# A change to a kernel

A Trainium2 kernel in Tile for eight cores. Each change is traced through the code before it is run; then its result is given, and at the end why.

## The inputs

From the reference program:

~~~python
kernel_name = 'mk_seq_postln_d1_jaxref_r8_38e36b'
~~~

The reference program's inputs, by name, type and shape, before any split over the cores:

~~~text
L0_attn_x: bfloat16 [32, 256, 128]
L0_attn_in_proj_w: bfloat16 [512, 128]
L0_attn_in_proj_b: bfloat16 [512]
L0_attn_conv_w: bfloat16 [256, 1, 4]
L0_attn_conv_b: bfloat16 [256]
L0_attn_A_log: bfloat16 [256, 16]
L0_attn_B_param: bfloat16 [256, 16]
L0_attn_C_param: bfloat16 [256, 16]
L0_attn_log_dt: bfloat16 [256]
L0_attn_out_proj_w: bfloat16 [128, 256]
L0_attn_out_proj_b: bfloat16 [128]
L0_ffn_shared_w1: bfloat16 [256, 128]
L0_ffn_shared_w2: bfloat16 [128, 256]
L0_ffn_expert_w1: bfloat16 [8, 256, 128]
L0_ffn_expert_w2: bfloat16 [8, 128, 256]
L0_ffn_router_w: bfloat16 [8, 128]
L0_ffn_ln_gamma: bfloat16 [128]
L0_ffn_ln_beta: bfloat16 [128]
~~~

## The kernel

This version passes the check below. Parts that the changes do not touch are left out, as marked.

~~~python
import concourse.bass as bass
from concourse import mybir
from concourse.libnrt import PhysicalAddress, get_dma_mask_from_physical, logical_to_physical_core_id
from concourse.masks import make_identity
BF = mybir.dt.bfloat16
F32 = mybir.dt.float32
ALU = mybir.AluOpType
ACTF = mybir.ActivationFunctionType
AX = mybir.AxisListType.X
PSUM = bass.MemoryType.PSUM
SHARD = ("core_a", "core_b", "hbm")
EPS = 1e-5
def input_shard_spec():
    return {
        "L0_attn_x": (SHARD, None, None),
        "L0_attn_A_log": (SHARD, None),
        "L0_attn_B_param": (SHARD, None),
        "L0_attn_C_param": (SHARD, None),
        "L0_attn_log_dt": (SHARD,),
        "L0_ffn_expert_w1": (SHARD, None, None),
        "L0_ffn_expert_w2": (SHARD, None, None),
    }
def kernel(tc, ins, outs):
    nc = tc.nc
    with (
        tc.sbuf_pool(name="cst", bufs=1) as cp,
        tc.sbuf_pool(name="wk", bufs=2) as wk,
        tc.tile_pool(name="psz", bufs=3, space=PSUM) as psz,
        tc.tile_pool(name="psa", bufs=2, space=PSUM) as psa,
        tc.tile_pool(name="psm", bufs=2, space=PSUM) as psm,
        tc.manual_schedule(),
        nc.allow_non_contiguous_dma(reason="small parameter vectors, toeplitz reads"),
    ):
        _body(tc, nc, ins, outs[0], cp, wk, psz, psa, psm)
def _body(tc, nc, ins, out, cp, wk, psz, psa, psm):
    A = {k.replace("L0_attn_", "").replace("L0_ffn_", ""): v for k, v in ins.items()}
    def sb(shape, dt, name):
        return cp.tile(shape, dt, name=name)
    EWall = sb([128, 8, 4, 128], BF, "EWall")
    U = [sb([128, 1024], BF, f"U{c}") for c in range(2)]
# ... lines 41 to 51 left out
    wq = sb([128, 2, 4, 128], BF, "wq")
# ... lines 53 to 57 left out
    ident = sb([128, 128], BF, "ident")
# ... lines 59 to 63 left out
    tri = sb([128, 64], BF, "tri")
# ... lines 65 to 74 left out
    C = [dict() for _ in chunks]
    H = [dict(), dict()]
    ph, phw = {}, {}
    def evac(b, eng):
        (nc.scalar.copy if eng == "act" else nc.vector.tensor_copy)(
            hc[:, 2 * b:2 * b + 2].rearrange("p t d -> p (t d)"), prv[b][:])
    def stats_act(b):
        for t in range(2):
            sq = wk.tile([128, 128], BF, name="sqa", tag="sqa")
            nc.scalar.activation(sq[:], prv[b][:, 128 * t:128 * t + 128], ACTF.Square, scale=128 ** -0.5,
                                 accum_out=mv[:, 2 * b + t:2 * b + t + 1])
    E1 = EPS * EPS / (1 + EPS)
    def stats(b):
        for t in range(2):
            sq = wk.tile([128, 128], BF, name="sq", tag="sq")
            p = hc[:, 2 * b + t, :]
            nc.vector.tensor_tensor_reduce(sq[:], p, p, 1.0 / 128, 0.0, ALU.mult, ALU.add, mv[:, 2 * b + t:2 * b + t + 1])
    def spow(b, nb):
        r = slice(2 * b, 2 * b + 2 * nb)
        nc.gpsimd.tensor_scalar(s[:, r], mv[:, r], E1, None, ALU.add)
        nc.gpsimd.tensor_tensor(s[:, r], s[:, r], mhalf[:, 0:2 * nb], ALU.pow)
    def s1pow():
        nc.gpsimd.tensor_scalar(s1[:], mv[:], EPS, None, ALU.add)
        nc.gpsimd.tensor_tensor(s1[:], s1[:], mhalf[:], ALU.pow)
    dgs = {}
    def ln1_dg(b):
        for t in (2 * b, 2 * b + 1):
            dgs[t] = wk.tile([128, 128], BF, name="dg", tag="dg", bufs=8)
            nc.vector.tensor_scalar(dgs[t][:], ident[:], s[:, t:t + 1], None, ALU.mult)
    def ln1_mm(b):
        if b == 1:
            t_ = [psm.tile([128, 128], F32, name="ph", tag="m"), psa.tile([128, 128], F32, name="ph", tag="r", bufs=2)]
            ph[b] = [x[:] for x in t_]
        else:
            t_ = psm.tile([128, 2, 128], F32, name="ph", tag="m")
            ph[b] = [t_[:, 0, :], t_[:, 1, :]]
            phw[b] = t_[:].rearrange("p t k -> p (t k)")
        for i in range(2):
            nc.tensor.matmul(ph[b][i], hc[:, 2 * b + i, :], dgs[2 * b + i][:], start=True, stop=True)
    hT = [sb([128, 512], BF, f"hT{h}") for h in range(2)]
    def ln1_hT(b, eng):
        dst = hT[b // 2][:, 256 * (b % 2):256 * (b % 2) + 256]
        for d, src in [(dst, phw[b])] if b in phw else [(dst[:, 128 * i:128 * i + 128], ph[b][i]) for i in range(2)]:
            if eng == "act":
                nc.scalar.activation(d, src, ACTF.Identity, bias=gbf[:, 1:2], scale=gbf[:, 0:1])
            else:
                nc.vector.tensor_scalar(d, src, gbf[:, 0:1], gbf[:, 1:2], ALU.mult, ALU.add)
    def logits(h):
        d = H[h]
        d["pl"] = psm.tile([128, 4, 8], F32, name="pl", tag="m")
        for t in range(4):
            nc.tensor.matmul(d["pl"][:, t, :], hT[h][:, t * 128:(t + 1) * 128], rwT[:], start=True, stop=True)
    def route_a(h):
        d = H[h]
        lm = sb([128, 4], F32, f"lm{h}")
        nc.vector.tensor_reduce(lm[:], d["pl"][:], AX, ALU.max)
        nc.vector.tensor_tensor(dl[:, 4 * h:4 * h + 4], d["pl"][:], lm[:].unsqueeze(2).broadcast_to([128, 4, 8]), ALU.subtract)
    def route_b(h):
        d = H[h]
        vv = sb([128, 4, 8], F32, f"vv{h}")
        d["v"] = sb([128, 4], BF, f"v{h}")
        nc.vector.scalar_tensor_tensor(vv[:], dl[:, 4 * h:4 * h + 4], 0.0, vidx[:], ALU.is_ge, ALU.mult)
        nc.vector.tensor_reduce(d["v"][:], vv[:], AX, ALU.max)
    def spread_mm(h):
        d = H[h]
        if h == 0:
            d["pv"] = [psa.tile([128, 256], F32, name="pv", tag="r", bufs=2), psz.tile([128, 256], F32, name="pv", tag="z")]
        else:
            d["pv"] = [psm.tile([128, 256], F32, name="pv", tag="m") for _ in range(2)]
        for t in range(4):
            nc.tensor.matmul(d["pv"][t // 2][:, (t % 2) * 128:(t % 2) * 128 + 128],
                             d["v"][:, t:t + 1].broadcast_to([128, 128]), ident[:], start=True, stop=True)
    vb = [sb([128, 512], BF, f"vb{h}") for h in range(2)]
    def spread(h, engs="da"):
        for i in range(2):
            (nc.vector.tensor_copy if engs[i] == "d" else nc.scalar.copy)(vb[h][:, 256 * i:256 * i + 256],
                                                                         H[h]["pv"][i][:])
# ... lines 152 to 159 left out
    def gate_a():
        nc.scalar.activation(th[:], dl[:], ACTF.Tanh, scale=-0.5)
        nc.gpsimd.tensor_scalar(den[:], th[:], 1.0, None, ALU.add)
        nc.gpsimd.tensor_scalar(th[:], th[:], -1.0, 1.0, ALU.mult, ALU.add)
    def gate_b():
        nc.vector.reciprocal(den[:], den[:])
        nc.gpsimd.tensor_tensor(th[:], th[:], den[:], ALU.mult)
    def gate_c():
        nc.vector.tensor_reduce(gs[:], th[:], AX, ALU.add)
        nc.gpsimd.tensor_tensor(xg[:], gs[:], s1[:], ALU.mult)
        for t in range(8):
            nc.gpsimd.tensor_scalar(x1g[:, t, :], hc[:, t, :], xg[:, t:t + 1], None, ALU.mult)
            if t == 3:
                nc.gpsimd.tensor_tensor(ge[:], gs[:], gs[:], ALU.mult)
                nc.gpsimd.tensor_scalar(ge[:], ge[:], EPS, None, ALU.mult)
    def mix(h, ts):
        for t in ts:
            nc.vector.scalar_tensor_tensor(sx[:, 4 * h + t, :], H[h]["pS"][:, t, :], gs[:, 4 * h + t:4 * h + t + 1],
                                           x1g[:, 4 * h + t, :], ALU.mult, ALU.add)
    def mix_mm(c):
        b0, nb = chunks[c]
        if c == 2:
            for t in range(2):
                nc.tensor.matmul(C[c]["pRt"][t][:], ident[:], sx[:, 2 * b0 + t, :], start=False, stop=False)
            return
        nc.tensor.matmul(C[c]["pR"][:].rearrange("p t k -> p (t k)"), ident[:],
                         sx[:, 2 * b0:2 * b0 + 2 * nb].rearrange("p t k -> p (t k)"), start=False, stop=False)
    def final_a(c):
# ... lines 188 to 199 left out
        nc.gpsimd.tensor_tensor(d["rs"][:], d["rs"][:], mhalf[:, 0:n], ALU.pow)
    def final_b(c, t, eng):
        d = C[c]
        if eng == "act":
            nc.scalar.mul(d["OUT"][:, t, :], d["pR"][:, t, :], d["rs"][:, t:t + 1])
        else:
            nc.vector.tensor_scalar(d["OUT"][:, t, :], d["pR"][:, t, :], d["rs"][:, t:t + 1], None, ALU.mult)
    def final_last():
# ... lines 208 to 219 left out
        nc.scalar.mul(d["OUT"][:, 0, :], d["pRt"][0][:], sd[:, 0:1])
        nc.vector.tensor_scalar(d["OUT"][:, 1, :], d["pRt"][1][:], sd[:, 1:2], None, ALU.mult)
    ov = out.rearrange("(r b) (p t) d -> b p r (t d)", b=4, t=2)
    def send(c, i):
# ... lines 224 to 226 left out
        for arm in tc.SwitchCoreId([mybir.EngineType.Pool, mybir.EngineType.SP]):
            rank = arm.logical % 8
            phys = [logical_to_physical_core_id(arm.logical - rank + r, arm.node_id_4) for r in range(8)]
            if rank:
                to = PhysicalAddress.from_phys(phys[0], node_id=arm.node_id_4)
                co.remote_dma(got[:, rank], src, remote_sem=co.sems[b], pid=to.pnc, routing_id=to.rid,
                              dma_engine_mask=get_dma_mask_from_physical(arm.pa.phys, phys[0]))
            else:
                if b == 0:
                    co.wait_entry_barrier(synchronizes=[OUTg[0][:]])
                inc = sum(bin(get_dma_mask_from_physical(phys[r], phys[0])).count("1") for r in range(1, 8))
                nc.sync.dma_start(out=ov[b][:, 0], in_=src)
                co.wait_inc(co.sems[b], inc, acquire=[OUTg[b][:]])
                nc.sync.dma_start(out=ov[b][:, 1:8], in_=got[:, 1:8])
    if True:
# ... lines 242 to 245 left out
        nc.gpsimd.dma_start(out=ldt[:], in_=A["log_dt"].rearrange("(h g r) -> g r h", h=2, g=4))
        def kload(eng, i, name):
            src = A[name].rearrange("(h g r) n -> g r h n", h=2, g=4)
            eng.dma_start(out=kpar[:, i, :].rearrange("g (r h n) -> g r h n", r=4, h=2), in_=src)
        kload(nc.scalar, 0, "A_log")
        nc.scalar.dma_start(out=cw[:].rearrange("p c t -> p (c t)"),
                            in_=A["conv_w"].rearrange("(p c) o t -> p (c o t)", c=2))
        nc.sync.dma_start(out=wx[:, 0].rearrange("p c k -> p (c k)"),
                            in_=ipw[0:256, :].rearrange("(p c) k -> p (c k)", c=2))
        make_identity(nc, ident[:])
        nc.gpsimd.iota(tau[:], [[1, 64]], base=0, channel_multiplier=0, allow_small_or_imprecise_dtypes=True)
        nc.gpsimd.memset(xT[:, :, 0:3], 0.0)
        cctx = tc.collective(replica_groups=[list(range(8))], sems=5,
                             shared_outs=[EWall[:], U[0][:], U[1][:], Yr[0][:], Yr[1][:]])
        with cctx as cc:
            nc.sync.dma_start(out=ib[:], in_=A["in_proj_b"][0:256].rearrange("(p c) -> p c", c=2))
# ... lines 262 to 269 left out
            nc.vector.tensor_copy(kpar[:, 3, :].rearrange("g (c n) -> g c n", n=16),
                                  ldt[:].unsqueeze(2).broadcast_to([4, 8, 16]))
            opb = sb([128, 8, 4, 32], BF, "opb")
            b2 = sb([128, 8], F32, "b2")
            nc.sync.dma_start(out=wx[:, 1], in_=ipw[256:512, :].rearrange("(c p) k -> p c k", c=2))
            for o, (n1, n2) in enumerate((("expert_w1", "expert_w2"), ("shared_w1", "shared_w2"))):
                w1 = A[n1]
                w2 = A[n2]
                if o == 0:
                    w1 = w1.rearrange("e f d -> (e f) d")
                    w2 = w2.rearrange("e f d -> (e f) d")
                nc.sync.dma_start(out=wq[:, o, 0:2, :], in_=w1.rearrange("(h p) d -> p h d", h=2))
                nc.sync.dma_start(out=wq[:, o, 2:4, :].rearrange("p h d -> p (h d)"), in_=w2[:, :])
                if o == 0:
                    nc.sync.dma_start(out=opw[:], in_=A["out_proj_w"][:, :])
# ... lines 285 to 291 left out
            def warmup(n, cols=512):
                pwm = psa.tile([128, 512], F32, name="pwm", tag="r", bufs=2)
                for _ in range(n):
                    nc.tensor.matmul(pwm[:, 0:cols], warm[:, 0:128], warm[:, 0:cols], start=True, stop=True)
            warmup(32, 96)
            kp2 = psm.tile([128, 4, 4], BF, name="kp2", tag="m")
            for i in (0, 3):
                nc.tensor.transpose(kp2[:, i, :], kpar[:, i, :], ident[0:4, 0:4])
            rate = sb([128, 4], F32, "rate")
            edt = sb([128, 4], F32, "edt")
            wgt = sb([128, 4], F32, "wgt")
            idh = ident[:].rearrange("p (r h a) -> p h r a", r=8, h=2)
            idm = sb([128, 2, 64], BF, "idm")
            nc.gpsimd.tensor_copy(idm[:].rearrange("p h (r a) -> p h r a", r=8), idh)
            kps = sb([128, 4, 4], F32, "kps")
            nc.vector.tensor_reduce(hm2[:], kmask[:].rearrange("p r h -> p h r"), AX, ALU.add)
            nc.vector.tensor_copy(kps[:, 0::3, :], kp2[:, 0::3, :])
            nc.vector.tensor_tensor(rate[:], kps[:, 0, :], kps[:, 3, :], ALU.add)
            nc.scalar.activation(rate[:], rate[:], ACTF.Exp)
            nc.scalar.activation(edt[:], kps[:, 3, :], ACTF.Exp)
            kE = sb([128, 4, 256], BF, "kE")
            kF = sb([128, 4, 64], F32, "kF")
            kx = sb([128, 4, 4], F32, "kx")
            nc.gpsimd.tensor_tensor(kF[:], rate[:].unsqueeze(2).broadcast_to([128, 4, 64]),
                                    tau[:].unsqueeze(1).broadcast_to([128, 4, 64]), ALU.mult)
            tdum = sb([1, 1], BF, "tdum")
            cwF = sb([128, 2, 4], F32, "cwF")
            diag = sb([128, 2, 4, 128], BF, "diag")
            nc.vector.tensor_copy(cwF[:], cw[:])
            def diags(ct):
                for k in range(4):
                    nc.vector.tensor_scalar(diag[:, ct, k], ident[:], cwF[:, ct, k:k + 1], None, ALU.mult)
            diags(0)
            cwf = sb([128, 2, 4], F32, "cwf")
            bu = sb([128, 2], F32, "bu")
            pc = sb([128, 2, 3], F32, "pc")
            nc.gpsimd.tensor_tensor(cwf[:], cw[:], ib[:].unsqueeze(2).broadcast_to([128, 2, 4]), ALU.mult)
            nc.gpsimd.tensor_copy(pc[:, :, 2:3], cwf[:, :, 0:1])
            nc.gpsimd.tensor_tensor(pc[:, :, 1:2], cwf[:, :, 0:1], cwf[:, :, 1:2], ALU.add)
            nc.gpsimd.tensor_tensor(pc[:, :, 0:1], pc[:, :, 1:2], cwf[:, :, 2:3], ALU.add)
            nc.gpsimd.tensor_tensor(bu[:], pc[:, :, 0], cwf[:, :, 3], ALU.add)
            nc.gpsimd.tensor_tensor(bu[:], bu[:], cb[:], ALU.add)
            nc.gpsimd.memset(tri[:], 1.0)
            for h in range(2):
                nc.gpsimd.affine_select(out=tri[64 * h:64 * h + 64], in_=tri[64 * h:64 * h + 64], pattern=[[1, 64]],
                                        base=-63, channel_multiplier=1, compare_op=ALU.is_ge, fill=0.0)
            nc.gpsimd.memset(onesm[:], 1.0 / 128)
            nc.gpsimd.memset(mhalf[:], -0.5)
            nc.gpsimd.memset(e1c[:], E1)
            WT = sb([128, 2, 4, 128], BF, "WT")
            W2T = sb([128, 8, 4, 8], BF, "W2T")
            pws = {}
            def wtap(ct):
                pws[ct] = (psm.tile([128, 2, 128], F32, name="pw", tag="m"),
                           psa.tile([128, 2, 128], F32, name="pw", tag="r", bufs=2))
                for i in range(2):
                    nc.tensor.matmul(pws[ct][i][:], wx[:, 0, ct, :], diag[:, ct, 2 * i:2 * i + 2], start=True, stop=True)
            def wcopy(ct):
                for i in range(2):
                    nc.vector.tensor_copy(WT[:, ct, 2 * i:2 * i + 2], pws[ct][i][:])
            pxs = {}
            def xtrans(bp):
                px = pxs[bp] = psz.tile([128, 2, 2, 128], BF, name="px", tag="z")
                for b in range(2):
                    for tt in range(2):
                        nc.tensor.transpose(px[:, b, tt, :], xs[:, 2 * bp + b, tt, :], ident[:])
            def xcopy(bp, eng):
                (nc.scalar.copy if eng == "act" else nc.vector.tensor_copy)(xT[:, 2 * bp:2 * bp + 2, 3:259].rearrange("k b (p t) -> k b p t", t=2),
                                      pxs[bp][:].rearrange("k b t p -> k b p t"))
            xtrans(0)
            warmup(1)
            xcopy(0, "act")
            for j, c in enumerate((64.0, 128.0, 192.0, -63.0)):
                nc.scalar.activation(kx[:, j], rate[:], ACTF.Exp, scale=c)
            nc.scalar.activation(kF[:], kF[:], ACTF.Exp)
            nc.scalar.activation(tdum[:], ones1[:], ACTF.Silu)
            nc.gpsimd.tensor_copy(kE[:, :, 0:64], kF[:])
            for j in range(3):
                nc.gpsimd.tensor_tensor(kE[:, :, 64 * j + 64:64 * j + 128], kF[:],
                                        kx[:, j].unsqueeze(2).broadcast_to([128, 4, 64]), ALU.mult)
            wtap(0)
            xtrans(1)
            wcopy(0)
            xcopy(1, "dve")
            diags(1)
            sc = sb([128, 2, 3], F32, "sc")
            hs = sb([128, 2, 3], F32, "hs")
            nhs = sb([128, 2, 3], F32, "nhs")
            EW = sb([128, 2, 4, 128], BF, "EW")
            qa = [sb([128, 4, 128], BF, f"qa{o}") for o in range(2)]
            qb = [sb([128, 4, 128], BF, f"qb{o}") for o in range(2)]
            def quant1a(o):
                nc.vector.tensor_reduce(sc[:, o, 0:2], wq[:, o, 0:2, :], AX, ALU.add, apply_absolute_value=True)
            def quant1b(o):
                nc.vector.tensor_reduce(sc[:, o, 2:3], wq[:, o, 2:4, :].rearrange("p h d -> p (h d)"), AX, ALU.add,
                                        apply_absolute_value=True)
            def quant2(o):
                nc.vector.tensor_scalar(sc[:, o, 0:2], sc[:, o, 0:2], 1.0 / 128, EPS, ALU.mult, ALU.max)
                nc.vector.tensor_scalar(sc[:, o, 2:3], sc[:, o, 2:3], 1.0 / 256, EPS, ALU.mult, ALU.max)
                nc.vector.tensor_scalar(hs[:, o], sc[:, o], 0.5, None, ALU.mult)
                nc.vector.tensor_scalar(nhs[:, o], sc[:, o], -0.5, None, ALU.mult)
            def quant3(o, j, eng=None):
                lo, hi = ((0, 1), (1, 2), (2, 4))[j]
                for q_, thr, op in ((qa, hs, ALU.is_gt), (qb, nhs, ALU.is_lt)):
                    e = nc.vector if q_ is qa else nc.gpsimd
                    if eng in (None, e):
                        e.tensor_scalar(q_[o][:, lo:hi, :], wq[:, o, lo:hi, :], thr[:, o, j:j + 1], sc[:, o, j:j + 1],
                                        op, ALU.mult)
            def quant4(o):
                nc.vector.tensor_tensor(qa[o][:], qa[o][:], qb[o][:], ALU.subtract)
            cen = sb([128, 128], BF, "cen")
            nc.gpsimd.tensor_tensor(cen[:], ident[:], onesm[:], ALU.subtract)
            def quant_t(o):
                pe = psm.tile([128, 4, 128], F32, name="pe", tag="m")
                for j in range(4):
                    nc.tensor.matmul(pe[:, j, :], qa[o][:, j, :], ident[:] if j < 2 else cen[:], start=True, stop=True)
                nc.scalar.copy(EW[:, o], pe[:])
            u = [sb([128, 4, 256], BF, f"u{c}") for c in range(2)]
            T = [sb([128, 8, 256], BF, f"T{q}") for q in range(2)]
            pTs = {}
            def kmm(q, rgs):
                for rg in rgs:
                    pool, tag = ((psa, "r"), (psm, "m"))[rg // 2]
                    pT = pTs[q, rg] = pool.tile([128, 2, 256], F32, name="pT", tag=tag, bufs=2)
                    for ii in range(2):
                        g = 2 * q + ii
                        nc.tensor.matmul(pT[:, ii, :], klhs[32 * rg:32 * rg + 32, g].rearrange("p h s -> p (h s)"),
                                         kE[32 * rg:32 * rg + 32, g, :], start=True, stop=True, tile_position=(32 * rg, 0))
            def kev(q, rg, eng):
                if eng == "act":
                    nc.scalar.copy(T[q][:, rg::4, :], pTs[q, rg][:])
                else:
                    nc.vector.tensor_copy(T[q][:, rg::4, :], pTs[q, rg][:])
            def kmaskT(q):
                nc.gpsimd.tensor_tensor(T[q][:, :, 0:64], T[q][:, :, 0:64], tri[:].unsqueeze(1).broadcast_to([128, 8, 64]),
                                        ALU.mult)
            def upart(ct, bp):
                pu = psz.tile([128, 2, 256], F32, name="pu", tag="z")
                for k in range(4):
                    nc.tensor.matmul(pu[:], WT[:, ct, k, :], xT[:, bp * 2:bp * 2 + 2, k:k + 256], start=(k == 0),
                                     stop=(k == 3))
                nc.vector.tensor_tensor(pu[:, :, 0:3], pu[:, :, 0:3], pc[:, ct, :].unsqueeze(1).broadcast_to([128, 2, 3]),
                                        ALU.subtract)
                nc.scalar.activation(u[ct][:, bp * 2:bp * 2 + 2, ::-1], pu[:], ACTF.Silu, bias=bu[:, ct:ct + 1])
            def usend(ct):
                return cc.remote_dma_broadcast_einops(
                    U[ct][:], u[ct][:].rearrange("p b t -> p (b t)"),
                    remote_sem=cc.sems[ct], rearrange="R (S a) f -> S (R a) f", sizes={"a": 16})
            klhs = sb([128, 4, 2, 64], BF, "klhs")
            upart(0, 0)
            upart(0, 1)
            kp3 = psm.tile([128, 2, 4], BF, name="kp3", tag="m")
            for i in (1, 2):
                nc.tensor.transpose(kp3[:, i - 1, :], kpar[:, i, :], ident[0:4, 0:4])
            wtap(1)
            wcopy(1)
            nc.vector.tensor_tensor(wgt[:], edt[:], kp3[:, 0, :], ALU.mult)
            nc.vector.tensor_tensor(wgt[:], wgt[:], kp3[:, 1, :], ALU.mult)
            nc.vector.tensor_tensor(wgt[:], wgt[:], kx[:, 3], ALU.mult)
            wm = sb([128, 4, 2], F32, "wm")
            nc.vector.tensor_tensor(wm[:], wgt[:].unsqueeze(2).broadcast_to([128, 4, 2]),
                                    hm2[:].unsqueeze(1).broadcast_to([128, 4, 2]), ALU.mult)
            uinc = [usend(0)]
            nc.vector.tensor_tensor(klhs[:], kF[:].unsqueeze(2).broadcast_to([128, 4, 2, 64]),
                                    wm[:].unsqueeze(3).broadcast_to([128, 4, 2, 64]), ALU.mult)
            nc.gpsimd.tensor_copy(b2[:], ibr[:])
            for b in range(2):
                nc.gpsimd.tensor_copy(opb[:, :, b].rearrange("o i (j r) -> o i j r", j=4),
                                      opw[:].rearrange("o (r i j) -> o i j r", r=8, i=8))
            nc.gpsimd.tensor_copy(opb[:, :, 2:4], opb[:, :, 0:2])
            pw2 = psm.tile([128, 2, 128], BF, name="pw2", tag="m")
            for ct in range(2):
                nc.tensor.transpose(pw2[:, ct, :], wx[:, 1, ct, :], ident[:])
            nc.scalar.copy(W2T[:].rearrange("k i j r -> k r i j"),
                           pw2[:].rearrange("k c (r i j) -> k (c r) i j", r=4, i=8))
            quant1a(0)
            upart(1, 0)
            quant1b(0)
            upart(1, 1)
            uinc.append(usend(1))
            quant2(0)
            quant3(0, 0, nc.gpsimd)
            kmm(0, range(4))
            kev(0, 0, "dve")
            kev(0, 1, "act")
            kev(0, 2, "dve")
            kev(0, 3, "act")
            kmm(1, range(4))
            kev(1, 0, "dve")
            kev(1, 1, "act")
            kmaskT(0)
            kev(1, 2, "dve")
            kev(1, 3, "act")
            nc.gpsimd.iota(vidx[:], [[0, 4], [-1, 8]], base=8, channel_multiplier=0, allow_small_or_imprecise_dtypes=True)
            gate2 = [sb([128, 2, 2, 256], BF, f"gate2{i}") for i in range(2)]
            pgs = {}
            def gates_mm(q, h, pool, tag):
                pg = pgs[q, h] = pool.tile([128, 2, 256], F32, name="pg", tag=tag)
                for ii in range(2):
                    i = 4 * h + 2 * q + ii
                    for b in range(4):
                        nc.tensor.matmul(pg[32 * b:32 * b + 32, ii, :], W2T[:, i].rearrange("k j r -> k (j r)"),
                                         xT[:, b, 3:259], start=True, stop=True, tile_position=(0, 32 * b))
            def gates_act(q, h):
                for ii in range(2):
                    i = 4 * h + 2 * q + ii
                    nc.scalar.activation(gate2[q][:, h, ii], pgs[q, h][:, ii], ACTF.Silu, bias=b2[:, i:i + 1])
            def gates(q, h, pool, tag):
                gates_mm(q, h, pool, tag)
                gates_act(q, h)
            UT = [sb([128, 4, 8, 4, 8], BF, f"UT{c}") for c in range(2)]
            def utrans(ct, kk):
                pool, tag = ((psz, "z"), (psa, "r"))[ct]
                pt = pool.tile([128, 2, 4, 64], F32, name="pt", tag=tag)
                for k2 in range(2):
                    k = 2 * kk + k2
                    for b in range(4):
                        s0 = b * 256 + (3 - k) * 64
                        for h in range(2):
                            nc.tensor.matmul(pt[64 * h:64 * h + 64, k2, b, :], U[ct][:, s0:s0 + 64], idm[:, h],
                                             start=True, stop=True, tile_position=(0, 64 * h))
                dst = UT[ct][:, 2 * kk:2 * kk + 2].rearrange("s k a b r -> s k b r a")
                src = pt[:].rearrange("s k b (r a) -> s k b r a", r=8)
                for k2 in range(2):
                    if kk == 0:
                        nc.vector.tensor_copy(dst[:, k2], src[:, k2])
                    else:
                        nc.scalar.copy(dst[:, k2], src[:, k2])
            opT = sb([128, 8, 128], BF, "opT")
            def opw_t(h):
                po = psa.tile([128, 4, 128], F32, name="po", tag="r", bufs=2)
                for i in range(4):
                    nc.tensor.matmul(po[:, i, :], opb[:, 4 * h + i].rearrange("o b c -> o (b c)"), cen[:], start=True,
                                     stop=True)
                nc.vector.tensor_copy(opT[:, 4 * h:4 * h + 4], po[:])
            Ys = [sb([128, 2, 2, 256], BF, f"Ys{i}") for i in range(2)]
            yinc = []
            pY = {}
            def conv(q):
                for h in range(2):
                    if (q, h) not in pY:
                        if (q, h) == (1, 1):
                            pY[q, h] = psa.tile([128, 2, 256], F32, name="pY", tag="s", bufs=1)
                        else:
                            pY[q, h] = psz.tile([128, 2, 256], F32, name="pY", tag="z")
                for ii in range(2):
                    for k in range(4):
                        for j in range(4):
                            for h in range(2):
                                ap = 2 * (2 * q + ii) + j // 2
                                nc.tensor.matmul(
                                    pY[q, h][32 * j:32 * j + 32, ii, 64 * k:256],
                                    UT[j % 2][64 * h:64 * h + 64, k, ap].rearrange("s b r -> s (b r)"),
                                    T[q][64 * h:64 * h + 64, 4 * ii + j, 0:256 - 64 * k],
                                    start=(k == 0), stop=(k == 3), tile_position=(64 * h, 32 * j))
            def ysend(q):
                nc.vector.tensor_copy(Ys[q][:, 0], pY[q, 0][:])
                nc.scalar.copy(Ys[q][:, 1], pY[q, 1][:])
                yinc.append(cc.remote_dma_broadcast_einops(
                    Yr[q][:].rearrange("p i t -> p (i t)"), Ys[q][:].rearrange("p h i t -> p (h i t)"),
                    remote_sem=cc.sems[2 + q], rearrange="R (j b S) f -> S (b j R) f", sizes={"j": 4, "b": 4}))
            cc.wait_inc(cc.sems[0], uinc[0], acquire=[U[0][:]])
            utrans(0, 0)
            utrans(0, 1)
            kmaskT(1)
            quant1a(1)
            quant1b(1)
            quant3(0, 1, nc.gpsimd)
            quant3(0, 2, nc.gpsimd)
            nc.gpsimd.tensor_copy(gbf[:], gb[:])
            nc.gpsimd.tensor_scalar(gbf[:, 0:1], gbf[:, 0:1], (1.0 + EPS) ** -0.5, None, ALU.mult)
            cc.wait_inc(cc.sems[1], uinc[1], acquire=[U[1][:]])
            utrans(1, 0)
            utrans(1, 1)
            gates(0, 0, psm, "m")
            po2 = psm.tile([128, 8], BF, name="po2", tag="m")
            nc.tensor.transpose(po2[:], rw[:], ident[0:8, 0:8])
            quant2(1)
            quant3(0, 0, nc.vector)
            quant3(0, 1, nc.vector)
            conv(0)
            ysend(0)
            conv(1)
            ysend(1)
            rwT = sb([128, 8], BF, "rwT")
            nc.vector.tensor_copy(rwT[:], po2[:])
            quant3(0, 2, nc.vector)
            for j in range(3):
                quant3(1, j, nc.gpsimd)
            opw_t(0)
            gates(0, 1, psm, "m")
            quant4(0)
            opw_t(1)
            gates(1, 0, psm, "m")
            prv = [psz.tile([128, 256], F32, name="pr", tag="z") for b in range(3)]
            prv.append(psa.tile([128, 256], F32, name="pr3", tag="s", bufs=1))
            def pr_init(b):
                nc.tensor.matmul(prv[b][:].rearrange("p (t k) -> p t k", t=2), bo[:].broadcast_to([128, 128]),
                                 cen[:].unsqueeze(1).broadcast_to([128, 2, 128]), start=True, stop=False)
                for tt in range(2):
                    nc.tensor.matmul(prv[b][:, tt * 128:tt * 128 + 128], xT[:, b, 3 + tt::2], cen[:], start=False,
                                     stop=False)
            pr_init(0)
            pr_init(1)
            gates(1, 1, psa, "r")
            quant_t(0)
            pr_init(2)
            pr_init(3)
            quant3(1, 0, nc.vector)
            quant3(1, 1, nc.vector)
            nc.scalar.activation(tdum[:], ones1[:], ACTF.Sqrt)
            quant_t(0)
            einc = cc.remote_dma_broadcast_einops(
                EWall[:].rearrange("p r j k -> p r (j k)"), EW[:, 0].rearrange("p j k -> p (j k)"),
                remote_sem=cc.sems[4], repeat="R p f -> S p R f")
            for q in range(2):
                cc.wait_inc(cc.sems[2 + q], yinc[q], acquire=[Yr[q][:]])
                g = wk.tile([128, 4, 256], BF, name="g", tag="g")
                nc.vector.tensor_tensor(g[:], Yr[q][:], gate2[q][:].rearrange("p h i t -> p (h i) t"), ALU.mult)
                if q == 1:
                    quant3(1, 2, nc.vector)
                    quant4(1)
                for h in range(2):
                    for ii in range(2):
                        for tt in range(2):
                            for b in range(4):
                                nc.tensor.matmul(prv[b][:, tt * 128:tt * 128 + 128], g[32 * b:32 * b + 32, 2 * h + ii, tt::2],
                                                 opT[32 * b:32 * b + 32, 4 * h + 2 * q + ii, :], start=False,
                                                 stop=(q == 1 and h == 1 and ii == 1 and tt == 1), tile_position=(32 * b, 0))
            cc.wait_inc(cc.sems[4], einc, acquire=[EWall[:]])
            def root(h):
                r = slice(4 * h, 4 * h + 4)
                nc.scalar.activation(s[:, r], mv[:, r], ACTF.Sqrt, bias=e1c[:])
                nc.vector.reciprocal(s[:, r], s[:, r])
            evac(0, "dve")
            stats_act(1)
            stats(0)
            evac(1, "act")
            evac(2, "dve")
            root(0)
            quant_t(1)
            warmup(5)
            ln1_dg(0)
# ... lines 635 to 639 left out
            stats_act(3)
            ln1_hT(0, "act")
            ln1_hT(1, "dve")
            root(1)
            nc.scalar.activation(tdum[:], ones1[:], ACTF.Silu)
            logits(0)
            route_a(0)
            ln1_dg(2)
            route_b(0)
            ln1_dg(3)
            evac(3, "act")
            s1pow()
    with tc.collective(replica_groups=[list(range(8))], sems=4, shared_outs=[o[:] for o in OUTg]) as co:
        steps = [(0, 8), (3, 8)] + [(0, e) for e in range(8)]
        steps += [(c, e) for c in (1, 2) for e in range(8)]
        SBC = 1
        hm = {}
        Ms = {}
        PM = (6, 7)
        def mask(i):
            if i <= 15 and i not in Ms:
                h, e = divmod(i, 8)
                eng, tag = (nc.gpsimd, f"Mp{i}") if i in PM else (nc.vector, "M")
                Ms[i] = wk.tile([128, 512], BF, name="M", tag=tag, bufs=1 if i in PM else 3)
                eng.tensor_scalar(Ms[i][:], vb[h][:], float(8 - e), None, ALU.is_equal)
        def masked(i):
            if i <= 15:
                h, e = divmod(i, 8)
                hm[i] = wk.tile([128, 512], BF, name="hm", tag="hm", bufs=4)
                nc.vector.tensor_tensor(hm[i][:], hT[h][:], Ms[i][:], ALU.mult)
        M2 = {}
        order2 = [(c, e) for c in (1, 2) for e in range(8)]
        def half(n):
            for m in range(n, min(n + 2, 16)):
                if m not in M2:
                    c, e = order2[m]
                    M2[m] = wk.tile([128, 256], BF, name="M2", tag="M2", bufs=3)
                    nc.vector.tensor_scalar(M2[m][:], vb[1][:, 256 * (c - 1):256 * c], float(8 - e), None, ALU.is_equal)
            c, e = order2[n]
            hm[c, e] = wk.tile([128, 256], BF, name="hm2", tag="hm2", bufs=8)
            nc.vector.tensor_tensor(hm[c, e][:], hT[1][:, 256 * (c - 1):256 * c], M2[n][:], ALU.mult)
        se_ = {}
        def w1(k, mid=None):
            c, e = steps[k]
            W = EW[:, 1] if e == 8 else EWall[:, e]
            if e == 8:
                rhs = hT[0 if c == 0 else 1][:]
            elif c == 0:
                rhs = hm[e][:]
            else:
                rhs = hm[c, e][:]
            N = rhs.shape[1]
            se = se_[k] = wk.tile([128, 2, N], BF, name="se", tag=f"se{N}", bufs=4 if N == 512 else 6)
            if N == 256:
                pz = psz.tile([128, 2, N], F32, name="pz", tag="z")
                for f in range(2):
                    nc.tensor.matmul(pz[:, f, :], W[:, f, :], rhs, start=True, stop=True)
                nc.scalar.activation(se[:], pz[:], ACTF.Silu)
            else:
                pz = [psz.tile([128, N], F32, name="pz", tag="z") for f in range(2)]
                for f in range(2):
                    nc.tensor.matmul(pz[f][:], W[:, f, :], rhs, start=True, stop=True)
                for f in range(2):
                    nc.scalar.activation(se[:, f, :], pz[f][:], ACTF.Silu)
                    if f == 0 and mid:
                        mid()
        def w2(k, ts=None):
            c, e = steps[k]
            W = EW[:, 1] if e == 8 else EWall[:, e]
            se = se_[k]
            n = se[:].shape[2] // 128
            if e == 8:
                acc = H[0 if c == 0 else 1]["pS"] = psa.tile([128, n, 128], F32, name="pS", tag="s", bufs=1)
            else:
                if e == 0:
                    if c == 2:
                        C[c]["pRt"] = [psa.tile([128, 128], F32, name="pR", tag="r", bufs=2),
                                       psa.tile([128, 128], F32, name="pRs", tag="s", bufs=1)]
                    else:
                        C[c]["pR"] = psa.tile([128, n, 128], F32, name="pR", tag="r", bufs=2)
                acc = C[c].get("pR")
            for t in range(n) if ts is None else ts:
                for f in range(2):
                    split = c == 2 and e < 8
                    nc.tensor.matmul(C[c]["pRt"][t][:] if split else acc[:, t, :], se[:, f, t * 128:(t + 1) * 128],
                                     W[:, 2 + f, :], start=(e in (0, 8) and (split or t == 0) and f == 0),
                                     stop=(e >= 7 and (split or t == n - 1) and f == 1))
        M_, X = (lambda i: (lambda: mask(i))), (lambda i: (lambda: masked(i)))
# ... lines 728 to 751 left out
        def early():
            ln1_mm(2)
            ln1_mm(3)
            ln1_hT(2, "dve")
            ln1_hT(3, "act")
            spread_mm(0)
            spread(0, "da")
# ... lines 759 to 792 left out
~~~

## The check

Each version is built for the chip and then run in the instruction-level simulator with its race detector on. The run must end, and the outputs must be finite and agree with the reference within bounds. A version can fail by a data race, a semaphore race, a deadlock, NaN or inf, wrong values, a read of memory that it has not written, or a refusal by the build. The simulator fills memory that was never written with NaN and refuses most reads of bytes that still belong to an earlier tile. Tile gives a tile its slot at its first write; tiles of one tag take their slots in the order in which the code first writes them, while other ready work may be reordered; a deadlock over slots is found when the kernel is built.

## Change 1, to the kernel above

~~~diff
--- before.py
+++ after.py
@@ -318,10 +318,11 @@
             cwF = sb([128, 2, 4], F32, "cwF")
             diag = sb([128, 2, 4, 128], BF, "diag")
             nc.vector.tensor_copy(cwF[:], cw[:])
-            def diags(ct):
-                for k in range(4):
+            def diags(ct, ks=range(4)):
+                for k in ks:
                     nc.vector.tensor_scalar(diag[:, ct, k], ident[:], cwF[:, ct, k:k + 1], None, ALU.mult)
             diags(0)
+            diags(1, (0,))
             cwf = sb([128, 2, 4], F32, "cwf")
             bu = sb([128, 2], F32, "bu")
             pc = sb([128, 2, 3], F32, "pc")
@@ -346,8 +347,8 @@
                            psa.tile([128, 2, 128], F32, name="pw", tag="r", bufs=2))
                 for i in range(2):
                     nc.tensor.matmul(pws[ct][i][:], wx[:, 0, ct, :], diag[:, ct, 2 * i:2 * i + 2], start=True, stop=True)
-            def wcopy(ct):
-                for i in range(2):
+            def wcopy(ct, halves=(0, 1)):
+                for i in halves:
                     nc.vector.tensor_copy(WT[:, ct, 2 * i:2 * i + 2], pws[ct][i][:])
             pxs = {}
             def xtrans(bp):
@@ -373,23 +374,23 @@
             xtrans(1)
             wcopy(0)
             xcopy(1, "dve")
-            diags(1)
+            diags(1, (1,))
             sc = sb([128, 2, 3], F32, "sc")
             hs = sb([128, 2, 3], F32, "hs")
             nhs = sb([128, 2, 3], F32, "nhs")
             EW = sb([128, 2, 4, 128], BF, "EW")
             qa = [sb([128, 4, 128], BF, f"qa{o}") for o in range(2)]
             qb = [sb([128, 4, 128], BF, f"qb{o}") for o in range(2)]
-            def quant1a(o):
-                nc.vector.tensor_reduce(sc[:, o, 0:2], wq[:, o, 0:2, :], AX, ALU.add, apply_absolute_value=True)
-            def quant1b(o):
-                nc.vector.tensor_reduce(sc[:, o, 2:3], wq[:, o, 2:4, :].rearrange("p h d -> p (h d)"), AX, ALU.add,
-                                        apply_absolute_value=True)
-            def quant2(o):
-                nc.vector.tensor_scalar(sc[:, o, 0:2], sc[:, o, 0:2], 1.0 / 128, EPS, ALU.mult, ALU.max)
-                nc.vector.tensor_scalar(sc[:, o, 2:3], sc[:, o, 2:3], 1.0 / 256, EPS, ALU.mult, ALU.max)
-                nc.vector.tensor_scalar(hs[:, o], sc[:, o], 0.5, None, ALU.mult)
-                nc.vector.tensor_scalar(nhs[:, o], sc[:, o], -0.5, None, ALU.mult)
+            def quant1(o, js):
+                for j in js:
+                    lo, hi = ((0, 1), (1, 2), (2, 4))[j]
+                    ab = wk.tile([128, 2, 128], BF, name="ab", tag="ab")
+                    nc.scalar.activation(ab[:, 0:hi - lo], wq[:, o, lo:hi, :], ACTF.Abs, accum_out=sc[:, o, j:j + 1])
+            def quant2(o, eng=nc.gpsimd):
+                eng.tensor_scalar(sc[:, o, 0:2], sc[:, o, 0:2], 1.0 / 128, EPS, ALU.mult, ALU.max)
+                eng.tensor_scalar(sc[:, o, 2:3], sc[:, o, 2:3], 1.0 / 256, EPS, ALU.mult, ALU.max)
+                eng.tensor_scalar(hs[:, o], sc[:, o], 0.5, None, ALU.mult)
+                eng.tensor_scalar(nhs[:, o], sc[:, o], -0.5, None, ALU.mult)
             def quant3(o, j, eng=None):
                 lo, hi = ((0, 1), (1, 2), (2, 4))[j]
                 for q_, thr, op in ((qa, hs, ALU.is_gt), (qb, nhs, ALU.is_lt)):
@@ -397,14 +398,16 @@
                     if eng in (None, e):
                         e.tensor_scalar(q_[o][:, lo:hi, :], wq[:, o, lo:hi, :], thr[:, o, j:j + 1], sc[:, o, j:j + 1],
                                         op, ALU.mult)
-            def quant4(o):
-                nc.vector.tensor_tensor(qa[o][:], qa[o][:], qb[o][:], ALU.subtract)
             cen = sb([128, 128], BF, "cen")
             nc.gpsimd.tensor_tensor(cen[:], ident[:], onesm[:], ALU.subtract)
+            neg = sb([128, 2, 128], BF, "neg")
+            nc.gpsimd.tensor_scalar(neg[:, 0], ident[:], -1.0, None, ALU.mult)
+            nc.gpsimd.tensor_scalar(neg[:, 1], cen[:], -1.0, None, ALU.mult)
             def quant_t(o):
                 pe = psm.tile([128, 4, 128], F32, name="pe", tag="m")
                 for j in range(4):
-                    nc.tensor.matmul(pe[:, j, :], qa[o][:, j, :], ident[:] if j < 2 else cen[:], start=True, stop=True)
+                    nc.tensor.matmul(pe[:, j, :], qa[o][:, j, :], ident[:] if j < 2 else cen[:], start=True, stop=False)
+                    nc.tensor.matmul(pe[:, j, :], qb[o][:, j, :], neg[:, j // 2], start=False, stop=True)
                 nc.scalar.copy(EW[:, o], pe[:])
             u = [sb([128, 4, 256], BF, f"u{c}") for c in range(2)]
             T = [sb([128, 8, 256], BF, f"T{q}") for q in range(2)]
@@ -422,12 +425,14 @@
                     nc.scalar.copy(T[q][:, rg::4, :], pTs[q, rg][:])
                 else:
                     nc.vector.tensor_copy(T[q][:, rg::4, :], pTs[q, rg][:])
-            def kmaskT(q):
-                nc.gpsimd.tensor_tensor(T[q][:, :, 0:64], T[q][:, :, 0:64], tri[:].unsqueeze(1).broadcast_to([128, 8, 64]),
+            def kmaskT(q, eng):
+                eng.tensor_tensor(T[q][:, :, 0:64], T[q][:, :, 0:64], tri[:].unsqueeze(1).broadcast_to([128, 8, 64]),
                                         ALU.mult)
-            def upart(ct, bp):
+            def upart(ct, bp, mid=None):
                 pu = psz.tile([128, 2, 256], F32, name="pu", tag="z")
                 for k in range(4):
+                    if k == 2 and mid:
+                        mid()
                     nc.tensor.matmul(pu[:], WT[:, ct, k, :], xT[:, bp * 2:bp * 2 + 2, k:k + 256], start=(k == 0),
                                      stop=(k == 3))
                 nc.vector.tensor_tensor(pu[:, :, 0:3], pu[:, :, 0:3], pc[:, ct, :].unsqueeze(1).broadcast_to([128, 2, 3]),
@@ -439,12 +444,15 @@
                     remote_sem=cc.sems[ct], rearrange="R (S a) f -> S (R a) f", sizes={"a": 16})
             klhs = sb([128, 4, 2, 64], BF, "klhs")
             upart(0, 0)
-            upart(0, 1)
+            diags(1, (2, 3))
+            def weights1():
+                wtap(1)
+                wcopy(1, (0,))
+            upart(0, 1, weights1)
+            wcopy(1, (1,))
             kp3 = psm.tile([128, 2, 4], BF, name="kp3", tag="m")
             for i in (1, 2):
                 nc.tensor.transpose(kp3[:, i - 1, :], kpar[:, i, :], ident[0:4, 0:4])
-            wtap(1)
-            wcopy(1)
             nc.vector.tensor_tensor(wgt[:], edt[:], kp3[:, 0, :], ALU.mult)
             nc.vector.tensor_tensor(wgt[:], wgt[:], kp3[:, 1, :], ALU.mult)
             nc.vector.tensor_tensor(wgt[:], wgt[:], kx[:, 3], ALU.mult)
@@ -452,8 +460,6 @@
             nc.vector.tensor_tensor(wm[:], wgt[:].unsqueeze(2).broadcast_to([128, 4, 2]),
                                     hm2[:].unsqueeze(1).broadcast_to([128, 4, 2]), ALU.mult)
             uinc = [usend(0)]
-            nc.vector.tensor_tensor(klhs[:], kF[:].unsqueeze(2).broadcast_to([128, 4, 2, 64]),
-                                    wm[:].unsqueeze(3).broadcast_to([128, 4, 2, 64]), ALU.mult)
             nc.gpsimd.tensor_copy(b2[:], ibr[:])
             for b in range(2):
                 nc.gpsimd.tensor_copy(opb[:, :, b].rearrange("o i (j r) -> o i j r", j=4),
@@ -464,24 +470,19 @@
                 nc.tensor.transpose(pw2[:, ct, :], wx[:, 1, ct, :], ident[:])
             nc.scalar.copy(W2T[:].rearrange("k i j r -> k r i j"),
                            pw2[:].rearrange("k c (r i j) -> k (c r) i j", r=4, i=8))
-            quant1a(0)
+            quant1(0, (0, 1))
             upart(1, 0)
-            quant1b(0)
+            quant1(0, (2,))
+            nc.vector.tensor_tensor(klhs[:], kF[:].unsqueeze(2).broadcast_to([128, 4, 2, 64]),
+                                    wm[:].unsqueeze(3).broadcast_to([128, 4, 2, 64]), ALU.mult)
             upart(1, 1)
             uinc.append(usend(1))
-            quant2(0)
-            quant3(0, 0, nc.gpsimd)
             kmm(0, range(4))
             kev(0, 0, "dve")
-            kev(0, 1, "act")
-            kev(0, 2, "dve")
+            kev(0, 1, "dve")
+            kev(0, 2, "act")
             kev(0, 3, "act")
-            kmm(1, range(4))
-            kev(1, 0, "dve")
-            kev(1, 1, "act")
-            kmaskT(0)
-            kev(1, 2, "dve")
-            kev(1, 3, "act")
+            kmaskT(0, nc.gpsimd)
             nc.gpsimd.iota(vidx[:], [[0, 4], [-1, 8]], base=8, channel_multiplier=0, allow_small_or_imprecise_dtypes=True)
             gate2 = [sb([128, 2, 2, 256], BF, f"gate2{i}") for i in range(2)]
             pgs = {}
@@ -501,8 +502,7 @@
                 gates_act(q, h)
             UT = [sb([128, 4, 8, 4, 8], BF, f"UT{c}") for c in range(2)]
             def utrans(ct, kk):
-                pool, tag = ((psz, "z"), (psa, "r"))[ct]
-                pt = pool.tile([128, 2, 4, 64], F32, name="pt", tag=tag)
+                pt = psz.tile([128, 2, 4, 64], F32, name="pt", tag="z")
                 for k2 in range(2):
                     k = 2 * kk + k2
                     for b in range(4):
@@ -530,7 +530,7 @@
             def conv(q):
                 for h in range(2):
                     if (q, h) not in pY:
-                        if (q, h) == (1, 1):
+                        if (q, h) == (0, 1):
                             pY[q, h] = psa.tile([128, 2, 256], F32, name="pY", tag="s", bufs=1)
                         else:
                             pY[q, h] = psz.tile([128, 2, 256], F32, name="pY", tag="z")
@@ -553,35 +553,37 @@
             cc.wait_inc(cc.sems[0], uinc[0], acquire=[U[0][:]])
             utrans(0, 0)
             utrans(0, 1)
-            kmaskT(1)
-            quant1a(1)
-            quant1b(1)
-            quant3(0, 1, nc.gpsimd)
-            quant3(0, 2, nc.gpsimd)
+            kmm(1, range(4))
+            kev(1, 0, "dve")
+            kev(1, 2, "act")
+            kev(1, 3, "act")
+            quant2(0)
+            quant3(0, 0, nc.gpsimd)
             nc.gpsimd.tensor_copy(gbf[:], gb[:])
             nc.gpsimd.tensor_scalar(gbf[:, 0:1], gbf[:, 0:1], (1.0 + EPS) ** -0.5, None, ALU.mult)
             cc.wait_inc(cc.sems[1], uinc[1], acquire=[U[1][:]])
             utrans(1, 0)
             utrans(1, 1)
+            kev(1, 1, "dve")
+            kmaskT(1, nc.vector)
+            quant1(1, range(3))
+            conv(0)
+            ysend(0)
             gates(0, 0, psm, "m")
+            conv(1)
+            ysend(1)
             po2 = psm.tile([128, 8], BF, name="po2", tag="m")
             nc.tensor.transpose(po2[:], rw[:], ident[0:8, 0:8])
+            for j in (1, 2):
+                quant3(0, j, nc.gpsimd)
             quant2(1)
-            quant3(0, 0, nc.vector)
-            quant3(0, 1, nc.vector)
-            conv(0)
-            ysend(0)
-            conv(1)
-            ysend(1)
-            rwT = sb([128, 8], BF, "rwT")
-            nc.vector.tensor_copy(rwT[:], po2[:])
-            quant3(0, 2, nc.vector)
             for j in range(3):
                 quant3(1, j, nc.gpsimd)
             opw_t(0)
             gates(0, 1, psm, "m")
-            quant4(0)
             opw_t(1)
+            rwT = sb([128, 8], BF, "rwT")
+            nc.vector.tensor_copy(rwT[:], po2[:])
             gates(1, 0, psm, "m")
             prv = [psz.tile([128, 256], F32, name="pr", tag="z") for b in range(3)]
             prv.append(psa.tile([128, 256], F32, name="pr3", tag="s", bufs=1))
@@ -591,26 +593,17 @@
                 for tt in range(2):
                     nc.tensor.matmul(prv[b][:, tt * 128:tt * 128 + 128], xT[:, b, 3 + tt::2], cen[:], start=False,
                                      stop=False)
-            pr_init(0)
-            pr_init(1)
             gates(1, 1, psa, "r")
-            quant_t(0)
-            pr_init(2)
-            pr_init(3)
-            quant3(1, 0, nc.vector)
-            quant3(1, 1, nc.vector)
+            for b in range(4):
+                pr_init(b)
             nc.scalar.activation(tdum[:], ones1[:], ACTF.Sqrt)
             quant_t(0)
-            einc = cc.remote_dma_broadcast_einops(
-                EWall[:].rearrange("p r j k -> p r (j k)"), EW[:, 0].rearrange("p j k -> p (j k)"),
-                remote_sem=cc.sems[4], repeat="R p f -> S p R f")
             for q in range(2):
                 cc.wait_inc(cc.sems[2 + q], yinc[q], acquire=[Yr[q][:]])
                 g = wk.tile([128, 4, 256], BF, name="g", tag="g")
                 nc.vector.tensor_tensor(g[:], Yr[q][:], gate2[q][:].rearrange("p h i t -> p (h i) t"), ALU.mult)
-                if q == 1:
-                    quant3(1, 2, nc.vector)
-                    quant4(1)
+                for j in range(3):
+                    quant3(q, j, nc.vector)
                 for h in range(2):
                     for ii in range(2):
                         for tt in range(2):
@@ -618,6 +611,10 @@
                                 nc.tensor.matmul(prv[b][:, tt * 128:tt * 128 + 128], g[32 * b:32 * b + 32, 2 * h + ii, tt::2],
                                                  opT[32 * b:32 * b + 32, 4 * h + 2 * q + ii, :], start=False,
                                                  stop=(q == 1 and h == 1 and ii == 1 and tt == 1), tile_position=(32 * b, 0))
+            quant_t(0)
+            einc = cc.remote_dma_broadcast_einops(
+                EWall[:].rearrange("p r j k -> p r (j k)"), EW[:, 0].rearrange("p j k -> p (j k)"),
+                remote_sem=cc.sems[4], repeat="R p f -> S p R f")
             cc.wait_inc(cc.sems[4], einc, acquire=[EWall[:]])
             def root(h):
                 r = slice(4 * h, 4 * h + 4)
~~~

### Trace

1. The diff, hunk by hunk.
- `diags(ct, ks=range(4))`; `diags(1, (0,))` moves before the `cwf` work (diag, vector).
- `wcopy(ct, halves)` can copy one half (WT; `pws` in tags m and r).
- `diags(1, (1,))` replaces `diags(1)`.
- `quant1a/b` become `quant1`: scalar Abs into new tile `ab` (wk), `accum_out` into sc. `quant2` defaults to gpsimd.
- `quant4` is removed; `neg` (cst) is added; `quant_t` accumulates qa and qb matmuls in `pe` (tag m).
- `kmaskT(q, eng)`; `upart` gains `mid`; `diags(1, (2, 3))` and `weights1` run around `upart(0, 1)`.
- klhs moves after `quant1(0, (2,))`; `kmm(1)` and its kev calls move after `utrans(0, *)`.
- `utrans` always uses tag z; pY (0,1) takes tag s instead of (1,1).
- quant2, quant3, conv, gates, po2 and rwT are reordered.
- `pr_init` moves after `gates(1, 1)`; one early `quant_t(0)` is removed and the other stays; einc moves behind the q loop; the vector `quant3` calls move into the q loop.

2. Does `wtap(1)` read all of diag[:, 1]? It reads `diag[:, ct, 2 * i:2 * i + 2]` for i = 0, 1, so k = 0..3. Writers: (0,) early, (1,) after `xcopy(1)`, (2, 3) after `upart(0, 0)`. `weights1` runs inside `upart(0, 1)`, later than all three. Covered.

3. Does `upart(1, 0)` find all of WT[:, 1]? `wcopy(1, (0,))` writes taps 0 and 1, and `wcopy(1, (1,))` writes taps 2 and 3 right after `upart(0, 1)`. Both precede `upart(1, 0)`. The wtap matmuls sit inside an open accumulation in `pu` after k = 1, but they write banks of tags m and r, while `pu` is in z. `start=True` clears bits only in its own 2 KiB bank, as the Trainium skill's PSUM page has it, so `pu` keeps its sum.

4. Slots. PSUM is z 3, r 2, s 1, m 2: eight banks. `kmm(0)` takes r, r, m, m, all evacuated by the four kev(0, *). pw2 is read before that by the W2T copy. `kmm(1)` again takes r, r, m, m. kev(1,0), (1,2), (1,3) free one r and both m; kev(1,1) comes after `utrans(1, 1)`, which now uses z, so nothing needing r stands between. On z, four pt tiles rotate over three slots, each copied within its own call. conv(0): (0,0) in z, (0,1) in s; conv(1): two in z. ysend(0) reads the s tile long before pr3 takes s; three prv tiles take z after pY (1,*) are read. No cycle shows up.

5. klhs: `kmm(0, ...)` reads it after its new place; wm and kF come earlier. T[1] is masked by `kmaskT(1, nc.vector)` after all four kev(1, *), and conv(1) follows. T[0] is masked on gpsimd before conv(0). Each producer precedes its reader.

6. sc and thresholds. quant1(0) writes sc[:, 0, 0], 1 and 2 in three accumulations. `ab` is [128, 2, 128]; for j = 0 the write is [128, 1, 128], for j = 2 it is [128, 2, 128], and wq[:, o, 2:4] has that same shape. quant2(0) follows, then quant3(0, 0, nc.gpsimd). For o = 1: quant1(1), quant2(1), then gpsimd quant3(1, j). In order.

7. Now qa and qb. In quant3 the engine is chosen by `e = nc.vector if q_ is qa else nc.gpsimd`, and work is issued only where `if eng in (None, e)`. So a call with `nc.gpsimd` writes qb alone; only a call with `nc.vector` (or None) writes qa.
Calls for o = 0 after the change:
- `quant3(0, 0, nc.gpsimd)`: qb[0][:, 0:1].
- `quant3(0, j, nc.gpsimd)`, j = 1, 2: qb[0][:, 1:2] and [:, 2:4].
- in the loop at q = 0, `quant3(q, j, nc.vector)`, j = 0, 1, 2: qa[0][:, 0:1], [:, 1:2], [:, 2:4].
The three earlier vector calls, `quant3(0, 0, nc.vector)`, `quant3(0, 1, nc.vector)` and `quant3(0, 2, nc.vector)`, are removed, and so is `quant4(0)`, which also wrote qa[0].

8. Who reads qa[0] first? After the four `pr_init` calls comes the Sqrt dummy, then the unchanged line `quant_t(0)`, still ahead of `for q in range(2):`. Its j = 0 trip runs `nc.tensor.matmul(pe[:, j, :], qa[o][:, j, :], ident[:], start=True, stop=False)` with qa[0][:, 0, :] as stationary operand. Trips j = 1, 2, 3 read the other three blocks. No write of qa[0] has been issued by then; the first comes at q = 0, after `cc.wait_inc(cc.sems[2], ...)`. Is there an unseen writer? qa is created by a printed line, and the text from there to this call has no left-out lines. qa comes from the cst pool under its own name, so nobody else fills those bytes for it.

9. Can reordering rescue that read? The dependency tracker makes a later write wait for an earlier read (a write after a read), so the vector writes cannot be placed ahead of these matmuls. On every schedule the matmul reads 128 columns per block of a tile with no writer. qb[0] is complete there, as are ident, cen and neg.

10. Was this call harmless before? Earlier the first `quant_t(0)` came after all of qa[0] and qb[0] and after `quant4(0)`. The repeated call recomputed the same EW[:, 0]. Now the second `quant_t(0)`, after the loop, sees full qa[0] and is the one einc sends; the first result would be overwritten in EW[:, 0]. That does not undo the first read itself, which meets NaN fill or a tile that has not yet been given a slot.

11. The remaining places, briefly. In `quant_t` the pair for each j (start, then accumulate) finishes before the next j's `start=True` clears the bank's bits, so earlier finished blocks keep their data. `quant_t(1)` comes after the q = 1 vector quant3 calls. rwT is written before `logits`. The einc wait stays after its send.

12. Weighing: slots, order and PSUM groups close. One fault is certain on every schedule: the early `quant_t(0)` reads qa[0] before its first write. The forecast is a failure as a read of never-written memory; NaN on the way is the nearest alternative label, with a build refusal behind it.

Verdict before the run: it reads memory that it has not written, or goes out of bounds (chance of passing: 3 in 100).

### Result

The version read memory that it had not written, or went out of bounds.

~~~text
concourse.bass_interp.WorkerFailure: Worker process crashed during simulation: 1 (exit code 1), 2 (exit code 1), 3 (exit code 1), 4 (exit code 1), 5 (exit code 1), 6 (exit code 1), 7 (exit code 1), 8 (exit code 1)
Worker 1 raised RuntimeError: Attempt to read data for sbuf tensor qa0_314 (id: 79) accessed memory that's uninitialized
(The other workers' errors are in this exception's `raised`, and on stderr.)
~~~

## Trying a fix

Steps 7 and 8 found it: the message's sbuf tensor `qa0_314` is `qa[0]`, named `qa0`, read by the `quant_t(0)` that stands after the Sqrt dummy. The suffix 314, id 79 and worker numbers 1 to 8 are the tool's labels. Every core runs this same early call, so all eight stop.

~~~diff
--- before.py
+++ after.py
@@ -598,5 +598,4 @@
                 pr_init(b)
             nc.scalar.activation(tdum[:], ones1[:], ACTF.Sqrt)
-            quant_t(0)
             for q in range(2):
                 cc.wait_inc(cc.sems[2 + q], yinc[q], acquire=[Yr[q][:]])
~~~

The `quant_t(0)` after the q loop remains, behind all three vector writes of `qa[0]` and all gpsimd writes of `qb[0]`, and it feeds the send of `EW[:, 0]`. Removing the early call frees one tile of tag m and takes away no needed result. The risk is a second fault that the crash hid, such as in the new Abs sums or the reordered slots; none shows in the printed lines. Chance of passing: 88 in 100.

The patched version passed the check.

The run confirms that the version passes the check once the early `quant_t(0)` is gone; it was not run on a chip. The patch cures the fault, because no read of `qa[0]` is left ahead of its writers. It gives up only a product that the later `quant_t(0)` overwrites, and keeps the rest of change 1. Moving the vector calls of `quant3` for o = 0 back ahead of that call should also serve (not run), but would undo a part of the change.

## Why change 1 failed

The deciding rule is that the bytes a plain matmul, such as those in `quant_t`, reads must have been written before it reads them, even where its result is later replaced. It comes from the message and the stated check. Before the change, the three vector calls of `quant3` for o = 0 and `quant4(0)` stood ahead of both `quant_t(0)` calls.

On a chip the early product would be garbage in `EW[:, 0]`, but the later call rewrites every block of `pe`, each opened with `start=True`, and then all of `EW[:, 0]` before the send. The printed code therefore shows only the checker objecting (not run).

The trace in hindsight. The verdict before the run was right. Steps 7 and 8 decided it, and they hold. Step 9 rightly shuts out reordering, and step 10 rightly notes that the earlier call had been a harmless repeat.

The count in step 4 holds: from `utrans(0, 0)` up to the loop, z carries four `pt`, then three `pY`, then three `prv`.

The patched version's pass settles the open doubts over slots, `diag`, `klhs` and the `pe` accumulation for the simulator.

To carry over. When a change moves some of a tile's writes later, list every call of the consumer, repeated ones included, and check that each still follows the writes of all the bytes that it reads.
